# A change to a kernel

A Trainium2 kernel in Tile for eight cores. Each change is traced through the code before it is run; then its result is given, and at the end why.

## The inputs

From the reference program:

~~~python
kernel_name = 'mk_adj_resnorm_d2_adj_r2_f175dc'
_drawn_inputs = setup_float32
def setup_float32(seed: int=0):
    np.random.seed(seed)
    _w = jnp.asarray
    def _rec_inputs():
        import jax
        import jax.numpy as jnp
        _gk = jax.random.key(0)
        x = 7.22e-05 + 1 * jax.random.normal(jax.random.fold_in(_gk, 1), (4096, 256), jnp.float32)
        _w = (1.0 + jnp.arange(4096, dtype=jnp.float32)) ** (-0.5)
        _w = _w / _w.mean()
        _pij = jnp.clip(0.00195312 * _w[:, None] * _w[None, :], 0.0, 1.0)
        _a = jax.random.uniform(jax.random.fold_in(_gk, 2), (4096, 4096)) < _pij
        _a = jnp.logical_or(_a, jnp.eye(4096, dtype=bool))
        _af = _a.astype(jnp.float32)
        _af = _af * jax.random.uniform(jax.random.fold_in(_gk, 3), (4096, 4096), jnp.float32, 0.05, 1)
        adj = _af
        return (x, adj)
    x, adj = _rec_inputs()
    def _L0_gnn_setup():
        import jax, jax.numpy as jnp
        import numpy as np
        N, NFEAT, NHID = (8192, 256, 256)
        def _gc_layer(x, adj, W):
            support = adj @ x
            h = jnp.concatenate([x, support], axis=1)
            return h @ W
        key = jax.random.key(0)
        k1, k2, k3, k4 = jax.random.split(key, 4)
        x = jax.random.normal(k1, (N, NFEAT), dtype=jnp.float32)
        adj = jax.random.uniform(k2, (N, N), dtype=jnp.float32)
        stdv1 = 1.0 / np.sqrt(NHID)
        W1 = jax.random.uniform(k3, (2 * NFEAT, NHID), dtype=jnp.float32, minval=-stdv1, maxval=stdv1)
        W2 = jax.random.uniform(k4, (2 * NHID, NHID), dtype=jnp.float32, minval=-stdv1, maxval=stdv1)
        return {'x': x, 'adj': adj, 'W1': W1, 'W2': W2}
    _L0_gnn_all = _L0_gnn_setup()
    _L0_gnn_in = {k: v for k, v in _L0_gnn_all.items() if k in ('W1', 'W2')}
    del _L0_gnn_all
    def _L1_gnn_setup():
        import jax, jax.numpy as jnp
        import numpy as np
        N = 4096
        D_IN = 256
        D_OUT = 256
        EDGE_P = 0.004
        def _xavier_uniform(key, fan_in, fan_out):
            bound = np.sqrt(6.0 / (fan_in + fan_out))
            return jax.random.uniform(key, (fan_in, fan_out), jnp.float32, -bound, bound)
        key = jax.random.key(0)
        kx, ks, kw, ku = jax.random.split(key, 4)
        x = jax.random.normal(kx, (N, D_IN), dtype=jnp.float32)
        S = (jax.random.uniform(ks, (N, N), dtype=jnp.float32) < EDGE_P).astype(jnp.float32)
        W = _xavier_uniform(kw, D_IN, D_OUT)
        U = _xavier_uniform(ku, D_OUT, D_OUT)
        return {'x': x, 'S': S, 'W': W, 'U': U}
    _L1_gnn_all = _L1_gnn_setup()
    _L1_gnn_in = {k: v for k, v in _L1_gnn_all.items() if k in ('W', 'U')}
    del _L1_gnn_all
    return {'x': x, 'adj': adj, 'L0_gnn_W1': _L0_gnn_in['W1'], 'L0_gnn_W2': _L0_gnn_in['W2'], 'L1_gnn_W': _L1_gnn_in['W'], 'L1_gnn_U': _L1_gnn_in['U']}
def setup_float32(seed=0):
    import zlib
    import numpy as np
    out = dict(_drawn_inputs(seed))
    spreads = {}
    factors = {}
    for name, (base, spread) in spreads.items():
        noise = np.random.default_rng([zlib.crc32(name.encode()), seed]).standard_normal(out[name].shape)
        drawn = base * np.exp(spread * noise) if base else spread * noise
        out[name] = jnp.asarray(drawn.astype(out[name].dtype))
    for name, factor in factors.items():
        out[name] = (out[name] * factor).astype(out[name].dtype)
    return out
def setup_inputs():
    return {k: jnp.asarray(v).astype(jnp.bfloat16) for k, v in setup_float32(0).items()}
~~~

## The kernel

This version passes the check below. Lines that stand in the diff are not repeated here, as marked.

~~~python
import contextlib
import concourse.bass as bass
import concourse.tile as tile
from concourse import mybir
from concourse.masks import make_identity
BF = mybir.dt.bfloat16
# ... lines 7 to 12 stand in the diff
def input_shard_spec():
    return {"adj": (("core_a", "core_b", "hbm"), None)}
def kernel(tc, ins, outs):
    nc = tc.nc
    x, adj, out = ins["x"], ins["adj"], outs[0]
    pid_sp = nc.sync.partition_id()
    pid_dve = nc.vector.partition_id()
    with contextlib.ExitStack() as st:
        const = st.enter_context(tc.tile_pool(name="const", bufs=1))
# ... lines 22 to 28 stand in the diff
        make_identity(nc, ident[:])
        mhalf = const.tile([128, 2], F32, name="mhalf")
# ... lines 31 to 64 stand in the diff
        Am = const.tile([128, 2, 256], BF, name="Am")
# ... lines 66 to 83 stand in the diff
                nc.tensor.matmul(p[:], selfT[:, f, t * 128:(t + 1) * 128], W[:, f, :], start=(f == 0), stop=False)
# ... lines 85 to 192 stand in the diff
                    for f in range(2):
                        nc.tensor.matmul(p[:, g, :], Am[:, f, g * 128:(g + 1) * 128], x1T[:, t, f, :],
                                         start=(f == 0), stop=(f == 1))
                nc.scalar.copy(out=qT[:, t], in_=p[:])
                p = po.tile([128, 256], F32, name="hrp", tag="o")
# ... lines 198 to 224 stand in the diff
                    nc.vector.tensor_copy(out=x1T[:, t], in_=tp[:])
                    inc = cc.remote_dma_broadcast_einops(X1T[t], x1T[:, t], remote_sem=cc.sems[t],
                                                         repeat="R p f i -> S p R f i")
                    cc.wait_inc(cc.sems[t], inc, acquire=[X1T[t]])
                def hr_send(h):
# ... lines 230 to 245 stand in the diff
                q_hr(0)
                rows2(3)
                x1_send(2)
                q_hr(1)
                x1_send(3)
                q_hr(2)
# ... lines 252 to 346 stand in the diff
~~~

## The check

Each version is built for the chip and then run in the instruction-level simulator with its race detector on. The run must end, and the outputs must be finite and agree with the reference within bounds. A version can fail by a data race, a semaphore race, a deadlock, NaN or inf, wrong values, a read of memory that it has not written, or a refusal by the build. The simulator fills memory that was never written with NaN and refuses most reads of bytes that still belong to an earlier tile. Tile gives a tile its slot at its first write; tiles of one tag take their slots in the order in which the code first writes them, while other ready work may be reordered; a deadlock over slots is found when the kernel is built.

## Change 1, to the kernel above

~~~diff
--- before.py
+++ after.py
@@ -7,6 +7,7 @@
 F32 = mybir.dt.float32
 ALU = mybir.AluOpType
 ACTF = mybir.ActivationFunctionType
+ENG = mybir.EngineType
 NEG = -1.0e30
 EPS = 1e-5
 GROUPS = [list(range(8))]
@@ -22,7 +23,7 @@
         big = st.enter_context(tc.tile_pool(name="big", bufs=1))
         work = st.enter_context(tc.tile_pool(name="work", bufs=2))
         small = st.enter_context(tc.tile_pool(name="small", bufs=4))
-        pa = st.enter_context(tc.tile_pool(name="pa", bufs=4, space=bass.MemoryType.PSUM))
+        pa = st.enter_context(tc.tile_pool(name="pa", bufs=2, space=bass.MemoryType.PSUM))
         pt = st.enter_context(tc.tile_pool(name="pt", bufs=2, space=bass.MemoryType.PSUM))
         po = st.enter_context(tc.tile_pool(name="po", bufs=2, space=bass.MemoryType.PSUM))
         ident = const.tile([128, 128], BF, name="ident")
@@ -31,34 +32,18 @@
         nc.vector.memset(mhalf[:], -0.5)
         A = [big.tile([128, 2, 4096], BF, name="A%d" % h, tag="abuf", bufs=2) for h in range(2)]
         X = [big.tile([128, 16, 256], BF, name="X%d" % h, tag="xx%d" % h) for h in range(2)]
+        AT = big.tile([128, 32, 512], BF, name="AT")
+        MB = big.tile([128, 4, 4096], BF, name="MB")
+        H1p = [big.tile([128, 2, 8, 256], BF, name="H1%d" % h, tag="h1%d" % h) for h in range(2)]
+        H1 = [H1p[s // 2][:, s % 2] for s in range(4)]
+        X1p = [big.tile([128, 2, 8, 2, 128], BF, name="X1T%d" % h, tag="xx%d" % h) for h in range(2)]
+        X1T = [X1p[c // 2][:, c % 2] for c in range(4)]
+        HR = [big.tile([128, 8, 2, 256], BF, name="HR%d" % h, tag="hr%d" % h) for h in range(2)]
         xl = const.tile([128, 4, 256], BF, name="xl")
         W1 = const.tile([128, 4, 256], BF, name="W1")
         W2 = const.tile([128, 4, 256], BF, name="W2")
         Wt = const.tile([128, 2, 256], BF, name="Wt")
         Ut = const.tile([128, 2, 256], BF, name="Ut")
-        def load_a(eng, h, c0, c1):
-            eng.dma_start(out=A[h][:, :, c0:c1],
-                          in_=adj[h * 256:(h + 1) * 256, c0:c1].rearrange("(t p) j -> p t j", p=128))
-        def load_x(eng, c0, c1):
-            eng.dma_start(out=X[c0 // 2048][:, c0 % 2048 // 128:((c1 - 1) % 2048 + 1) // 128, :], in_=x[c0:c1, :].rearrange("(k p) f -> p k f", p=128))
-        with tc.manual_schedule(engines={mybir.EngineType.SP}):
-            cuts = [0, 512, 1024, 2048, 3072, 4096]
-            for c0, c1 in zip(cuts[:-1], cuts[1:]):
-                load_a(nc.sync, 0, c0, c1)
-                load_x(nc.sync, c0, c1)
-            nc.sync.dma_start(out=xl[:], in_=x[bass.ds(pid_sp * 512, 512), :].rearrange("(t p) f -> p t f", p=128))
-            nc.sync.dma_start(out=W1[:], in_=ins["L0_gnn_W1"].rearrange("(k p) f -> p k f", p=128))
-            for c in range(4):
-                load_a(nc.sync, 1, c * 1024, (c + 1) * 1024)
-            nc.sync.dma_start(out=W2[:], in_=ins["L0_gnn_W2"].rearrange("(k p) f -> p k f", p=128))
-            nc.sync.dma_start(out=Wt[:], in_=ins["L1_gnn_W"].rearrange("(k p) f -> p k f", p=128))
-            nc.sync.dma_start(out=Ut[:], in_=ins["L1_gnn_U"].rearrange("(k p) f -> p k f", p=128))
-        AT = big.tile([128, 32, 512], BF, name="AT")
-        MB = big.tile([128, 4, 4096], BF, name="MB")
-        H1 = [big.tile([128, 8, 2, 256], BF, name="H1%d" % h, tag="h1%d" % h) for h in range(2)]
-        X1p = [big.tile([128, 2, 8, 2, 128], BF, name="X1T%d" % h, tag="xx%d" % h) for h in range(2)]
-        X1T = [X1p[c // 2][:, c % 2] for c in range(4)]
-        HR = [big.tile([128, 8, 2, 256], BF, name="HR%d" % h, tag="hr%d" % h) for h in range(2)]
         UT = const.tile([128, 2, 256], BF, name="UT")
         WT = const.tile([128, 2, 256], BF, name="WT")
         V = const.tile([128, 2, 256], BF, name="V")
@@ -66,18 +51,32 @@
         y1 = const.tile([128, 4, 256], F32, name="y1")
         x1b = const.tile([128, 4, 256], BF, name="x1b")
         ob = const.tile([128, 4, 256], BF, name="ob")
-        hl = const.tile([128, 4, 256], BF, name="hl")
-        hr = const.tile([128, 4, 256], BF, name="hr")
+        hl = const.tile([128, 4, 256], BF, name="hl", tag="hl")
         xlT = const.tile([128, 2, 512], BF, name="xlT")
         hlT = const.tile([128, 2, 512], BF, name="hlT")
         x1T = const.tile([128, 4, 2, 128], BF, name="x1T")
         qT = const.tile([128, 4, 2, 128], BF, name="qT")
-        def transpose_rows(src, dst, t0, nt):
-            tp = pt.tile([128, 2, nt, 128], BF, name="tpr", tag="tp")
-            for f in range(2):
-                for t in range(nt):
-                    nc.tensor.transpose(tp[:, f, t, :], src[:, t0 + t, f * 128:(f + 1) * 128], ident[:])
-            nc.vector.tensor_copy(out=dst[:, :, t0 * 128:(t0 + nt) * 128].rearrange("p f (t i) -> p f t i", t=nt), in_=tp[:])
+        def after(inst, *others):
+            for o in others:
+                tc.add_manual_dep(inst.ins, o.ins.name, mybir.DependencyInfo(
+                    mybir.DependencyClass.Sync, mybir.DependencyReason.DATA), reason="dma order")
+        def load_at(h, c0, c1):
+            nc.sync.dma_start_transpose(out=AT[:, c0 // 128:c1 // 128, h * 256:(h + 1) * 256],
+                                        in_=adj[h * 256:(h + 1) * 256, c0:c1])
+        def load_x(c0, c1):
+            nc.sync.dma_start(out=X[c0 // 2048][:, c0 % 2048 // 128:((c1 - 1) % 2048 + 1) // 128, :],
+                              in_=x[c0:c1, :].rearrange("(k p) f -> p k f", p=128))
+        def load_w(dst, name):
+            return nc.sync.dma_start(out=dst[:], in_=ins[name].rearrange("(k p) f -> p k f", p=128))
+        with tc.manual_schedule(engines={ENG.SP}):
+            cuts = [0, 512, 1024, 2048, 3072, 4096]
+            for c0, c1 in zip(cuts[:-1], cuts[1:]):
+                load_at(0, c0, c1)
+                load_x(c0, c1)
+            nc.sync.dma_start(out=xl[:], in_=x[bass.ds(pid_sp * 512, 512), :].rearrange("(t p) f -> p t f", p=128))
+            load_w(W1, "L0_gnn_W1")
+            for c in range(4):
+                load_at(1, c * 1024, (c + 1) * 1024)
         def gc_rows(t, selfT, supT, W):
             p = po.tile([128, 256], F32, name="hrow", tag="o")
             for f in range(2):
@@ -85,108 +84,112 @@
             for f in range(2):
                 nc.tensor.matmul(p[:], supT[f], W[:, 2 + f, :], start=False, stop=(f == 1))
             return p
-        ev = [0]
-        def adj_T(h, k0, nk):
-            tp = pt.tile([128, nk, 2, 128], BF, name="tpa", tag="tp")
-            for kk in range(nk):
-                for t in range(2):
-                    nc.tensor.transpose(tp[:, kk, t, :], A[h][:, t, (k0 + kk) * 128:(k0 + kk + 1) * 128], ident[:])
-            dst = AT[:, k0:k0 + nk, h * 256:(h + 1) * 256].rearrange("p k (t i) -> p k t i", t=2)
-            ev[0] += 1
-            if ev[0] % 2:
-                nc.vector.tensor_copy(out=dst, in_=tp[:])
-            else:
-                nc.scalar.copy(out=dst, in_=tp[:])
-        def layernorm_stats(src, nt):
-            mv = small.tile([128, 2, 2], F32, name="mv")
-            for t in range(nt):
-                stats = small.tile([128, 6], F32, name="stats")
-                nc.vector.bn_stats(out=stats[:], in_=src[:, t, :])
-                nc.vector.bn_aggr(out=mv[:, t, :], in_=stats[:])
-            ve = small.tile([128, 2], F32, name="ve")
-            rstd = small.tile([128, 2], F32, name="rstd")
-            nc.gpsimd.tensor_scalar(out=ve[:, 0:nt], in0=mv[:, 0:nt, 1], scalar1=EPS, scalar2=None, op0=ALU.add)
-            nc.gpsimd.tensor_tensor(out=rstd[:, 0:nt], in0=ve[:, 0:nt], in1=mhalf[:, 0:nt], op=ALU.pow)
+        def transpose_rows(src, dst, t0, nt):
+            tp = pt.tile([128, 2, nt, 128], BF, name="tpr", tag="tp")
+            for f in range(2):
+                for t in range(nt):
+                    nc.tensor.transpose(tp[:, f, t, :], src[:, t0 + t, f * 128:(f + 1) * 128], ident[:])
+            nc.vector.tensor_copy(out=dst[:, :, t0 * 128:(t0 + nt) * 128].rearrange("p f (t i) -> p f t i", t=nt), in_=tp[:])
+        def ln_stats(src):
+            mv = small.tile([128, 2], F32, name="mv")
+            stats = small.tile([128, 6], F32, name="stats")
+            ve = small.tile([128, 1], F32, name="ve")
+            rstd = small.tile([128, 1], F32, name="rstd")
+            nc.vector.bn_stats(out=stats[:], in_=src)
+            nc.vector.bn_aggr(out=mv[:], in_=stats[:])
+            nc.gpsimd.tensor_scalar(out=ve[:], in0=mv[:, 1:2], scalar1=EPS, scalar2=None, op0=ALU.add)
+            nc.gpsimd.tensor_tensor(out=rstd[:], in0=ve[:], in1=mhalf[:, 0:1], op=ALU.pow)
             return mv, rstd
-        ENG = mybir.EngineType
+        def ln_apply(dst, src, mv, rstd):
+            nc.vector.tensor_scalar(out=dst, in0=src, scalar1=mv[:, 0:1], scalar2=rstd[:],
+                                    op0=ALU.subtract, op1=ALU.mult)
         with tc.manual_schedule(engines={ENG.PE, ENG.DVE, ENG.Activation, ENG.Pool}):
-            with tc.collective(replica_groups=GROUPS, shared_outs=[H1[0][:], H1[1][:]], sems=2) as cc:
+            with tc.collective(replica_groups=GROUPS, shared_outs=[h_[:] for h_ in H1p], sems=4) as cc:
                 acc1 = {}
-                def mm1(h, g):
-                    if g == 0:
-                        acc1[h] = [pa.tile([128, 256], F32, name="acc%d" % f, tag="acc") for f in range(2)]
-                    for k in range(g * 4, g * 4 + 4):
+                def mm1(h, k0, k1):
+                    if k0 == 0:
+                        acc1[h] = pa.tile([128, 2, 512], F32, name="acc1", tag="acc")
+                    for k in range(k0, k1):
                         for f in range(2):
-                            nc.tensor.matmul(acc1[h][f][:], X[k // 16][:, k % 16, f * 128:(f + 1) * 128],
+                            nc.tensor.matmul(acc1[h][:, f, 0:256], X[k // 16][:, k % 16, f * 128:(f + 1) * 128],
                                              AT[:, k, h * 256:(h + 1) * 256], start=(k == 0), stop=(k == 31))
                 def evac1(h):
                     s = work.tile([128, 2, 256], BF, name="supT", tag="supT")
-                    nc.vector.tensor_copy(out=s[:, 0, :], in_=acc1[h][0][:])
-                    nc.scalar.copy(out=s[:, 1, :], in_=acc1[h][1][:])
+                    nc.vector.tensor_copy(out=s[:, 0, :], in_=acc1[h][:, 0, 0:256])
+                    nc.scalar.copy(out=s[:, 1, :], in_=acc1[h][:, 1, 0:256])
                     return s
                 def rows1(h, s):
-                    for t in range(2):
-                        p = gc_rows(2 * h + t, xlT, [s[:, f, t * 128:(t + 1) * 128] for f in range(2)], W1)
-                        if t == 0:
-                            nc.vector.tensor_scalar(out=hl[:, 2 * h + t, :], in0=p[:], scalar1=0.0, scalar2=None, op0=ALU.max)
+                    for tt in range(2):
+                        t = 2 * h + tt
+                        p = gc_rows(t, xlT, [s[:, f, tt * 128:(tt + 1) * 128] for f in range(2)], W1)
+                        if tt == 0:
+                            nc.vector.tensor_scalar(out=hl[:, t, :], in0=p[:], scalar1=0.0, scalar2=None, op0=ALU.max)
                         else:
-                            nc.scalar.activation(hl[:, 2 * h + t, :], p[:], ACTF.Relu)
-                    inc = cc.remote_dma_broadcast_einops(H1[h][:], hl[:, 2 * h:2 * h + 2, :], remote_sem=cc.sems[h],
-                                                         repeat="R p t f -> S p R t f")
-                    cc.wait_inc(cc.sems[h], inc, acquire=[H1[h][:]])
-                adj_T(0, 0, 4)
-                for g in range(8):
-                    if g < 7:
-                        adj_T(0, g * 4 + 4, 4)
-                    mm1(0, g)
-                adj_T(1, 0, 4)
+                            nc.scalar.activation(hl[:, t, :], p[:], ACTF.Relu)
+                        inc = cc.remote_dma_broadcast_einops(H1[t], hl[:, t, :], remote_sem=cc.sems[t],
+                                                             repeat="R p f -> S p R f")
+                        cc.wait_inc(cc.sems[t], inc, acquire=[H1[t]])
+                mm1(0, 0, 32)
                 s0 = evac1(0)
+                mm1(1, 0, 8)
                 transpose_rows(xl, xlT, 0, 4)
-                adj_T(1, 4, 4)
-                mm1(1, 0)
                 rows1(0, s0)
-                for g in range(1, 8):
-                    if g < 7:
-                        adj_T(1, g * 4 + 4, 4)
-                    mm1(1, g)
-                    if g == 2:
-                        transpose_rows(hl, hlT, 0, 2)
+                mm1(1, 8, 32)
                 s1 = evac1(1)
-                for src, dst in ((Ut, UT), (Wt, WT)):
-                    tp = pt.tile([128, 2, 2, 128], BF, name="tpw", tag="tp")
-                    for a in range(2):
-                        for b in range(2):
-                            nc.tensor.transpose(tp[:, b, a, :], src[:, a, b * 128:(b + 1) * 128], ident[:])
-                    nc.scalar.copy(out=dst[:].rearrange("p b (a i) -> p b a i", a=2), in_=tp[:])
+                transpose_rows(hl, hlT, 0, 2)
                 rows1(1, s1)
+                last_x1 = cc.last_trigger
+                transpose_rows(hl, hlT, 2, 2)
+            with tc.manual_schedule(engines={ENG.SP}):
+                rest = [load_w(W2, "L0_gnn_W2"), load_w(Wt, "L1_gnn_W"), load_w(Ut, "L1_gnn_U")]
+                for t in range(3):
+                    for c in range(2):
+                        rest.append(nc.sync.dma_start(out=A[t // 2][:, t % 2, c * 2048:(c + 1) * 2048],
+                                                      in_=adj[t * 128:(t + 1) * 128, c * 2048:(c + 1) * 2048]))
+                after(rest[0], last_x1)
+            def wtr(src, dst):
+                tp = pt.tile([128, 2, 2, 128], BF, name="tpw", tag="tp")
+                for a in range(2):
+                    for b in range(2):
+                        nc.tensor.transpose(tp[:, b, a, :], src[:, a, b * 128:(b + 1) * 128], ident[:])
+                nc.scalar.copy(out=dst[:].rearrange("p b (a i) -> p b a i", a=2), in_=tp[:])
             def wprep(lT, rr, dst):
                 for a in range(2):
                     p = po.tile([128, 256], F32, name="wp", tag="o")
                     for b in range(2):
                         nc.tensor.matmul(p[:], lT[:, b, a * 128:(a + 1) * 128], rr[:, b, :], start=(b == 0), stop=(b == 1))
                     nc.scalar.copy(out=dst[:, a, :], in_=p[:])
+            def mask(t):
+                src = A[t // 2][:, t % 2, :] if t < 3 else A3[:]
+                nc.vector.tensor_scalar(out=MB[:, t, :], in0=src, scalar1=0.0, scalar2=NEG,
+                                        op0=ALU.is_le, op1=ALU.mult)
+                dcols = bass.ds(pid_dve * 512 + t * 128, 128)
+                tmp = work.tile([128, 128], F32, name="dtmp", tag="y", bufs=2)
+                nc.vector.tensor_tensor(out=tmp[:], in0=src[:, dcols], in1=ident[:], op=ALU.add)
+                nc.vector.tensor_scalar(out=MB[:, t, dcols], in0=tmp[:], scalar1=0.0, scalar2=NEG,
+                                        op0=ALU.is_le, op1=ALU.mult)
             acc2 = {}
-            def layer2(hs, t):
-                if hs == 0:
-                    acc2[t] = pa.tile([128, 2, 128], F32, name="acc2", tag="acc")
-                n = 0
+            def layer2(s, t):
+                if s == 0 and t % 2 == 0:
+                    acc2[t] = pa.tile([128, 2, 512], F32, name="acc2", tag="acc")
+                ac = acc2[t // 2 * 2]
                 for r in range(8):
-                    for s in range(2):
-                        for f in range(2):
-                            nc.tensor.matmul(acc2[t][:, f, :], H1[hs][:, r, s, f * 128:(f + 1) * 128],
-                                             AT[:, r * 4 + hs * 2 + s, t * 128:(t + 1) * 128],
-                                             start=(hs == 0 and n == 0), stop=(hs == 1 and n >= 30), skip_group_check=True)
-                            n += 1
+                    for f in range(2):
+                        nc.tensor.matmul(ac[:, t % 2, f * 128:(f + 1) * 128], H1[s][:, r, f * 128:(f + 1) * 128],
+                                         AT[:, r * 4 + s, t * 128:(t + 1) * 128],
+                                         start=(s == 0 and r == 0 and f == 0), stop=(s == 3 and r == 7), skip_group_check=True)
             sup2 = {}
             def evac2(t):
                 sup2[t] = work.tile([128, 2, 128], BF, name="sup2", tag="sup2")
-                nc.scalar.copy(out=sup2[t][:], in_=acc2[t][:])
+                nc.scalar.copy(out=sup2[t][:], in_=acc2[t // 2 * 2][:, t % 2, 0:256].rearrange("p (f i) -> p f i", f=2))
             lnp = {}
             def rows2(t):
                 p = gc_rows(t, hlT, [sup2[t][:, f, :] for f in range(2)], W2)
                 nc.vector.scalar_tensor_tensor(out=y1[:, t, :], in0=p[:], scalar=0.0, in1=xl[:, t, :],
                                                op0=ALU.max, op1=ALU.add)
-                lnp[t] = layernorm_stats(y1[:, t:t + 1, :], 1)
+                lnp[t] = ln_stats(y1[:, t, :])
+                ln_apply(x1b[:, t, :], y1[:, t, :], *lnp[t])
+            hr = const.tile([128, 4, 256], BF, name="hr", tag="hl")
             def q_hr(t):
                 p = po.tile([128, 2, 128], F32, name="qp", tag="o")
                 for g in range(2):
@@ -198,27 +201,38 @@
                 for f in range(2):
                     nc.tensor.matmul(p[:], x1T[:, t, f, :], Wt[:, f, :], start=(f == 0), stop=(f == 1))
                 nc.scalar.copy(out=hr[:, t, :], in_=p[:])
-            layer2(0, 0)
+            for t in range(4):
+                layer2(0, t)
+            for t in range(4):
+                layer2(1, t)
+            wtr(Ut, UT)
+            wtr(Wt, WT)
+            layer2(2, 0)
             wprep(UT, WT, V)
-            transpose_rows(hl, hlT, 2, 2)
-            layer2(0, 1)
+            layer2(2, 1)
             wprep(WT, V, Am)
-            layer2(0, 2)
-            layer2(0, 3)
-            for t in range(4):
-                nc.vector.tensor_scalar(out=MB[:, t, :], in0=A[t // 2][:, t % 2, :], scalar1=0.0, scalar2=NEG,
-                                        op0=ALU.is_le, op1=ALU.mult)
-            for t in range(4):
-                dcols = bass.ds(pid_dve * 512 + t * 128, 128)
-                tmp = work.tile([128, 128], F32, name="dtmp", tag="y", bufs=2)
-                nc.vector.tensor_tensor(out=tmp[:], in0=A[t // 2][:, t % 2, dcols], in1=ident[:], op=ALU.add)
-                nc.vector.tensor_scalar(out=MB[:, t, dcols], in0=tmp[:], scalar1=0.0, scalar2=NEG,
-                                        op0=ALU.is_le, op1=ALU.mult)
+            layer2(2, 2)
+            layer2(2, 3)
+            mask(0)
+            mask(1)
+            ms, mx, sp = {}, {}, {}
+            def scores(t, c):
+                if c == 0:
+                    ms[t] = big.tile([128, 4096], F32, name="ms", tag="abuf", bufs=2)
+                    mx[t] = small.tile([128, 4], F32, name="mx")
+                p = sp[t, c] = pa.tile([128, 8, 128], F32, name="scp", tag="acc")
+                for rr in range(2):
+                    rs = slice(rr * 4, rr * 4 + 4)
+                    for f in range(2):
+                        nc.tensor.matmul(p[:, rs, :], qT[:, t, f, :], X1T[c][:, rs, f, :], start=(f == 0), stop=(f == 1))
+            def ttr(t, c):
+                msv = ms[t][:].rearrange("p (r c i) -> p r c i", r=8, c=4)
+                mbv = MB[:, t, :].rearrange("p (r c i) -> p r c i", r=8, c=4)
+                nc.vector.tensor_tensor_reduce(
+                    out=msv[:, :, c, :], in0=sp[t, c][:], in1=mbv[:, :, c, :], scale=1.0, scalar=-3.0e38,
+                    op0=ALU.add, op1=ALU.max, accum_out=mx[t][:, c:c + 1])
             with tc.collective(replica_groups=GROUPS, shared_outs=[X1p[0][:], X1p[1][:], HR[0][:], HR[1][:]], sems=6) as cc:
                 def x1_send(t):
-                    mv, rstd = lnp[t]
-                    nc.vector.tensor_scalar(out=x1b[:, t, :], in0=y1[:, t, :], scalar1=mv[:, 0, 0:1],
-                                            scalar2=rstd[:, 0:1], op0=ALU.subtract, op1=ALU.mult)
                     tp = pt.tile([128, 2, 128], BF, name="tpx", tag="tp")
                     for f in range(2):
                         nc.tensor.transpose(tp[:, f, :], x1b[:, t, f * 128:(f + 1) * 128], ident[:])
@@ -230,16 +244,16 @@
                     inc = cc.remote_dma_broadcast_einops(HR[h][:], hr[:, 2 * h:2 * h + 2, :], remote_sem=cc.sems[4 + h],
                                                          repeat="R p t f -> S p R t f")
                     cc.wait_inc(cc.sems[4 + h], inc, acquire=[HR[h][:]])
-                layer2(1, 0)
+                layer2(3, 0)
                 evac2(0)
-                layer2(1, 1)
+                layer2(3, 1)
                 rows2(0)
                 evac2(1)
-                layer2(1, 2)
+                layer2(3, 2)
                 rows2(1)
                 evac2(2)
                 x1_send(0)
-                layer2(1, 3)
+                layer2(3, 3)
                 rows2(2)
                 evac2(3)
                 x1_send(1)
@@ -252,95 +266,101 @@
                 hr_send(0)
                 q_hr(3)
                 hr_send(1)
+                last_x2 = cc.last_trigger
+            A3 = big.tile([128, 4096], BF, name="A3", tag="h10")
+            for c in range(2):
+                ld = nc.sync.dma_start(out=A3[:, c * 2048:(c + 1) * 2048],
+                                       in_=adj[384:512, c * 2048:(c + 1) * 2048])
+                after(ld, last_x2)
             for t in range(4):
                 dg = AT[:, :, t * 128:(t + 1) * 128][:, bass.ds(pid_dve * 4 + t, 1), :].rearrange("p o i -> p (o i)")
                 nc.vector.tensor_tensor(out=dg, in0=dg, in1=ident[:], op=ALU.add)
-            ms, mx = {}, {}
-            def scores(t, c):
-                if c == 0:
-                    ms[t] = big.tile([128, 4096], F32, name="ms", tag="abuf", bufs=2)
-                    mx[t] = small.tile([128, 8], F32, name="mx")
-                msv = ms[t][:].rearrange("p (r c i) -> p r c i", r=8, c=4)
-                mbv = MB[:, t, :].rearrange("p (r c i) -> p r c i", r=8, c=4)
-                for rr in range(2):
-                    n = c * 2 + rr
-                    rs = slice(rr * 4, rr * 4 + 4)
-                    p = pa.tile([128, 4, 128], F32, name="scp", tag="acc")
-                    for f in range(2):
-                        nc.tensor.matmul(p[:], qT[:, t, f, :], X1T[c][:, rs, f, :], start=(f == 0), stop=(f == 1))
-                    nc.vector.tensor_tensor_reduce(
-                        out=msv[:, rs, c, :], in0=p[:], in1=mbv[:, rs, c, :],
-                        scale=1.0, scalar=(-3.0e38 if n == 0 else mx[t][:, n - 1:n]), op0=ALU.add, op1=ALU.max,
-                        accum_out=mx[t][:, n:n + 1])
+            mask(2)
             es, ls = {}, {}
+            PTs = {}
             def softmax(t):
+                m = small.tile([128, 1], F32, name="m")
+                nc.vector.tensor_reduce(out=m[:], in_=mx[t][:], axis=mybir.AxisListType.X, op=ALU.max)
                 nm = small.tile([128, 1], F32, name="nm")
-                nc.vector.tensor_scalar(out=nm[:], in0=mx[t][:, 7:8], scalar1=-1.0, scalar2=None, op0=ALU.mult)
+                nc.vector.tensor_scalar(out=nm[:], in0=m[:], scalar1=-1.0, scalar2=None, op0=ALU.mult)
                 e = work.tile([128, 4096], BF, name="e", tag="e")
                 l = small.tile([128, 4], F32, name="l")
                 for q in range(4):
                     nc.scalar.activation(e[:, q * 1024:(q + 1) * 1024], ms[t][:, q * 1024:(q + 1) * 1024], ACTF.Exp,
                                          bias=nm[:], accum_out=l[:, q:q + 1])
                 es[t], ls[t] = e, l
+                if t < 3:
+                    for g in range(4):
+                        PTs[t, g] = work.tile([128, 8, 128], BF, name="PT", tag="PT", bufs=5)
+                        nc.sync.dma_start_transpose(out=PTs[t, g][:], in_=e[:, g * 1024:(g + 1) * 1024])
             OBp = [big.tile([128, 2, 8, 256], BF, name="OB%d" % t, tag="h1%d" % t) for t in range(2)]
             OB = [OBp[t // 2][:, t % 2] for t in range(4)]
-            PTs = {}
             def tr(t, g):
-                tp = pt.tile([128, 8, 128], BF, name="tpe", tag="tp")
-                for kk in range(8):
-                    k = g * 8 + kk
-                    nc.tensor.transpose(tp[:, kk, :], es[t][:, k * 128:(k + 1) * 128], ident[:])
-                PTs[t, g] = work.tile([128, 8, 128], BF, name="PT", tag="PT", bufs=3)
-                nc.vector.tensor_tensor(out=PTs[t, g][:], in0=tp[:],
-                                        in1=AT[:, g * 8:g * 8 + 8, t * 128:(t + 1) * 128], op=ALU.mult)
+                blk = AT[:, g * 8:g * 8 + 8, t * 128:(t + 1) * 128]
+                if t < 3:
+                    src = PTs[t, g]
+                else:
+                    src = pt.tile([128, 8, 128], BF, name="tpe", tag="tp")
+                    for kk in range(8):
+                        k = g * 8 + kk
+                        nc.tensor.transpose(src[:, kk, :], es[t][:, k * 128:(k + 1) * 128], ident[:])
+                    PTs[t, g] = work.tile([128, 8, 128], BF, name="PT", tag="PT", bufs=5)
+                nc.vector.tensor_tensor(out=PTs[t, g][:], in0=src[:], in1=blk, op=ALU.mult)
             ot = {}
-            def post(t, cc):
+            def post(t):
                 rl = small.tile([128, 1], F32, name="rl")
                 ll = small.tile([128, 1], F32, name="ll")
                 nc.vector.tensor_reduce(out=ll[:], in_=ls[t][:], axis=mybir.AxisListType.X, op=ALU.add)
                 nc.vector.reciprocal(out=rl[:], in_=ll[:])
-                y = work.tile([128, 1, 256], F32, name="y", tag="y", bufs=2)
-                nc.vector.scalar_tensor_tensor(out=y[:, 0, :], in0=ot[t][:], scalar=rl[:], in1=x1b[:, t, :], op0=ALU.mult, op1=ALU.add)
-                mv, rstd = layernorm_stats(y, 1)
-                return y, mv, rstd
-            def post2(t, cc, y, mv, rstd):
-                nc.vector.tensor_scalar(out=ob[:, t, :], in0=y[:, 0, :], scalar1=mv[:, 0, 0:1], scalar2=rstd[:, 0:1],
-                                        op0=ALU.subtract, op1=ALU.mult)
-                inc = cc.remote_dma_broadcast_einops(OB[t], ob[:, t, :], remote_sem=cc.sems[t],
-                                                     repeat="R p f -> S p R f")
-                cc.wait_inc(cc.sems[t], inc, acquire=[OB[t]])
-                nc.sync.dma_start(out=out[:, :].rearrange("(r t p) f -> t p r f", t=4, p=128)[t], in_=OB[t])
+                y = work.tile([128, 256], F32, name="y", tag="y", bufs=2)
+                nc.vector.scalar_tensor_tensor(out=y[:], in0=ot[t][:], scalar=rl[:], in1=x1b[:, t, :], op0=ALU.mult, op1=ALU.add)
+                return y, ln_stats(y[:])
+            def post2(t, y, st_):
+                ln_apply(ob[:, t, :], y[:], *st_)
             with tc.collective(replica_groups=GROUPS, shared_outs=[o_[:] for o_ in OBp], sems=4) as cc:
-                scores(0, 0)
-                scores(1, 0)
-                scores(0, 1)
-                scores(0, 2)
-                scores(0, 3)
+                def send_out(t):
+                    inc = cc.remote_dma_broadcast_einops(OB[t], ob[:, t, :], remote_sem=cc.sems[t],
+                                                         repeat="R p f -> S p R f")
+                    cc.wait_inc(cc.sems[t], inc, acquire=[OB[t]])
+                    nc.sync.dma_start(out=out[:, :].rearrange("(r t p) f -> t p r f", t=4, p=128)[t], in_=OB[t])
+                for t, c in ((0, 0), (0, 1), (0, 2), (0, 3)):
+                    scores(t, c)
+                    ttr(t, c)
                 softmax(0)
-                queue = [(1, 1), (1, 2), (1, 3)] + [(t, c) for t in (2, 3) for c in range(4)]
+                queue = [(t, c) for t in (1, 2, 3) for c in range(4)]
                 def fill():
                     if queue:
                         t, c = queue.pop(0)
                         scores(t, c)
+                        ttr(t, c)
                         if c == 3:
                             softmax(t)
+                            if t == 1:
+                                mask(3)
+                fill()
                 fill()
                 tr(0, 0)
                 pend = None
                 for t in range(4):
                     ot[t] = po.tile([128, 256], F32, name="o", tag="o")
                     for g in range(4):
+                        fill()
                         if g < 3:
                             tr(t, g + 1)
                         elif t < 3:
                             tr(t + 1, 0)
-                        fill()
                         for kk in range(8):
                             k = g * 8 + kk
                             nc.tensor.matmul(ot[t][:], PTs[t, g][:, kk, :], HR[(k % 4) // 2][:, k // 4, k % 2, :],
                                              start=(k == 0), stop=(k == 31))
                         if g == 0 and t > 0:
-                            pend = post(t - 1, cc)
+                            pend = post(t - 1)
                         if g == 1 and t > 0:
-                            post2(t - 1, cc, *pend)
-                post2(3, cc, *post(3, cc))
+                            post2(t - 1, *pend)
+                            if t == 2:
+                                send_out(0)
+                                send_out(1)
+                            if t == 3:
+                                send_out(2)
+                post2(3, *post(3))
+                send_out(3)
~~~

### Trace

1. The hunks in order.
   - `ENG` moves to the top.
   - `pa` goes from `bufs=4` to `bufs=2`.
   - `AT`, `MB`, `H1p`, `X1p`, `HR` are declared earlier; `H1` becomes four views; `load_a` gives way to `load_at` (DMA transposes on SP).
   - `hl` gets tag `hl`, later shared by `hr`.
   - `adj_T` goes; layernorm becomes per-row `ln_stats`/`ln_apply`.
   - The first collective has four sends and `sems=4`.
   - `A` is loaded late for t=0..2, and `A3` (tag `h10`) serves t=3.
   - `mask`, `layer2(s, t)`, two-bank `acc1`/`acc2`/`scp`, `ttr`.
   - `PT` has `bufs=5`, filled by DMA transposes for t<3; output sends are delayed.

2. PSUM. `acc1` and `acc2` `[128, 2, 512]` F32 and `scp` `[128, 8, 128]` F32 are each 4096 B, two banks. `pa` takes 2×2=4 banks, `pt` 2 (2048 B at most), `po` 2: eight in all. Each `scores` matmul writes 4×128=512 fp32, one bank. `ttr` reads two banks at once, and the Trainium skill's Advanced Engine Details page says one instruction may read several PSUM banks.

3. Accumulation flags. `acc1` keeps f=0 and f=1 in separate banks, each with its own `start=(k == 0)`. `acc2` puts both f halves of one t in one bank; `start=(s == 0 and r == 0 and f == 0)` fires once per bank. The skill's PSUM page says that matmul clears the bits of the whole bank, so the f=1 columns find clear bits and overwrite, and s=1..3 add. A second start would have wiped f=0; there is none.

4. Slots of tag `acc`. `acc1[0]`, `acc1[1]`, then `acc2[0]` (after `evac1(0)`) and `acc2[2]` (after `evac1(1)`). `scp` (0,0) needs `acc2[0]`, released by `evac2(1)`. Every release precedes its taker on each engine. `evac2(0)` reads bank 0 while `layer2(3,1)` writes bank 1 of that tile: different banks.

5. Layout of `AT`. `adj_T` gave `AT[p, k, i] = adj[i, k*128+p]`. `load_at(0, 512, 1024)` writes `AT[:, 4:8, 0:256]` from rows 0..255, columns 512..1023, the blocked transpose of 2-byte data; HWDGE issues it and its 512-byte runs are 32-byte aligned. `layer2` pairs `H1[s][:, r]` with `AT[:, r * 4 + s, ...]`: global row r·512+s·128, as sent by core r for t=s.

6. Do transposes collide with each other or with sends? All are issued on `nc.sync`, one stream. The first send, in `rows1(0, s0)`, is traced after every `load_at`; Tile serializes transposes against remote-DMA sends. The last PT transposes come from `softmax(2)`. Counting `fill`: two before the loop, four at t=0 up to (2,1); (2,3) pops at t=1, g=1. `send_out(0)` comes at t=2, g=1. Locally the sends are later. Writes arriving from a faster core during a slower core's transposes can be part of the skill's hang condition on silicon; the printed check does not show that it models this.

7. `hl`/`hr` in one slot. The first write of `hr` is in `q_hr(0)`; the readers of `hl` are four broadcasts and two `transpose_rows`, the last before the first collective closes. `hr` waits for their release, and none of them depends on `q_hr`.

8. Tag `abuf`. `A[0]` is read by `mask(0)`, `mask(1)`; `A[1][:, 0]` by `mask(2)`. `A[1][:, 1]` is never written, and `src = A[t // 2][:, t % 2, :] if t < 3 else A3[:]` never reads it. `ms[0]` takes the slot of `A[0]`, `ms[1]` that of `A[1]` after `mask(2)`, `ms[2]` that of `ms[0]` after the four Exps of `softmax(0)`. No link goes backwards.

9. Tag `h10`: `H1p[0]`, `A3`, `OBp[0]`. All are 8192 B. `A3` loads after `last_x2` and after `layer2` has finished with `H1p[0]`. `OBp[0]` is named in `shared_outs` before `mask(3)` is traced. Can it be handed to peers too early, or wait for ever? A tile's release depends on all accessors, `mask(3)` included, so peers cannot get it early. `mask(3)` runs after `softmax(1)` at t=0, g=1, on DVE. Before it DVE needs `tr(0,0)` and thus the first PT transposes; those need `softmax(0)` only. Pool work after the collective's entry begins with `ln_stats` in `post(0)` at t=1, later than `mask(3)`. A cycle would need a PT transpose to wait for the ready signal of `OBp[0]`. No printed line makes that edge; how the ready signal is ordered is unseen. `MB[:, 3]` is written before `ttr(3, 0)`, which pops at t=1, g=2.

10. Tag `PT`, five slots. `softmax(0)` fills four. (1,0) takes the fifth; (1,1), (1,2), (1,3) follow the matmuls of (0,0), (0,1), (0,2); (2,0) follows (0,3); (2,3) follows (1,2). Those waits sit on SP. The next SP work that matters is the out DMA at t=2, so PE is never held by something queued behind them. (3,0), first written by DVE at t=2, g=3, needs (1,3), consumed at t=1. `e` for t=2 needs the t=0 transposes done, which they are before t=0's matmuls end. `tr` in place reads and writes the same elements. `tr(1,0)` at t=0, g=3 follows `softmax(1)`, so the key exists.

11. Space, in bytes. `big`: 32768 (abuf) + 16384 (xx) + 32768 (AT) + 32768 (MB) + 16384 (h1) + 16384 (hr) = 147456. `const`: 256 + 32 + 6144 + 6144 + 4096 + 14336 = 31008. `work`: 16384 (e) + 10240 (PT) + 2048 + 1024 + 2048 = 31744. `small`: ten tags × 4 × 32 = 1280 with 32-byte padding. Sum 211488, against 224−16, about 208 KiB. It fits by about 1,300 B.

12. The remaining vector code. `mx[t]` has all four columns written before `tensor_reduce`; `scalar=-3.0e38` seeds each. `mv[:, 0:1]` and `rstd[:]` are F32 `[128, 1]`. `post` returns `(y, (mv, rstd))`, matching `post2`. Output order: sends 0 and 1 at t=2, 2 at t=3, 3 at the end, each after its `post2`. `ot[2]` takes the slot of `ot[0]`, freed by `post(0)` at t=1. The diagonal add into `AT` follows every `layer2` read.

13. `after(rest[0], last_x1)` and `after(ld, last_x2)` make SP wait for an earlier trigger that needs nothing from those loads: no cycle. The internals of `cc.last_trigger` are not printed.

14. Weighing. No certain fault appears. The riskiest new access is `OBp[0]` taking the slot of `A3` while `mask(3)` is still to run; the release that depends on all accessors closes it, together with `mask(3)` preceding any Pool work or send that could need it. What remains is a deadlock through unseen ordering of the ready signal, and the narrow space margin. The forecast is that the version should pass.

Verdict before the run: it passes the check (chance of passing: 69 in 100).

### Result

The version deadlocked.

~~~text
concourse.bass_interp.DeadlockException: Deadlock detected!
Tile OB0_825 (needed by I-827, InstRemoteDMABroadcastHostgenTriggerAnt from kernel.py::320) is waiting for a slot of tag 'h10' of pool 'big' (bufs=1); all of that tag's slots are held by A3_814.
If the tiles on a line above must be live at the same time, raise bufs= for their tag or give some of them another tag.
Core 0, ins I-828, InstRegisterAlu from kernel.py::320 deadlocked waiting for instruction I-827, InstRemoteDMABroadcastHostgenTriggerAnt from kernel.py::320 to start in instruction I-828
Core 0, ins I-866, InstDmaTransposeAnt from kernel.py::295 deadlocked waiting for instruction I-827, InstRemoteDMABroadcastHostgenTriggerAnt from kernel.py::320 to start in instruction I-866
Core 0, ins I-868, InstDmaTransposeAnt from kernel.py::295 deadlocked waiting for instruction I-827, InstRemoteDMABroadcastHostgenTriggerAnt from kernel.py::320 to start in instruction I-868
Core 0, ins I-868, InstDmaTransposeAnt from kernel.py::295 deadlocked waiting for instruction I-866, InstDmaTransposeAnt from kernel.py::295 to start in instruction I-868
Core 0, ins I-870, InstDmaTransposeAnt from kernel.py::295 deadlocked waiting for instruction I-868, InstDmaTransposeAnt from kernel.py::295 to start in instruction I-870
Core 0, ins I-887, InstTensorTensor from kernel.py::308 deadlocked waiting for instruction I-866, InstDmaTransposeAnt from kernel.py::29
~~~

## Trying a fix

`OB0_825`, needed by I-827 (line 320, likely the third collective's ready signal), waits for the `h10` slot that `A3_814` holds. I-866 (295), a PT transpose of `softmax(0)`, waits for I-827, since Tile serializes transposes against remote sends. I-887 (308), the product in `tr(0, 0)`, is held in turn; its message is cut inside the I-866 name. On DVE, kept in program order, `mask(3)` comes after `tr(0, 0)` and `tr(0, 1)`, at the fourth `fill()`. `A3` is released only after `mask(3)`, so the ring closes. Step 9 described it but denied its transpose edge. The change's late `mask(3)` set it off. The last read of `A3` has to precede the first PT transpose. Moving `mask(3)` beside `mask(2)` does that and needs no bytes; a separate 8192 B slot exceeds step 11's margin of about 1,300 B. `OBp[1]` follows only `H1p[1]`, finished before the collective.

~~~diff
--- before.py
+++ after.py
@@ -277,4 +277,5 @@
                 nc.vector.tensor_tensor(out=dg, in0=dg, in1=ident[:], op=ALU.add)
             mask(2)
+            mask(3)
             es, ls = {}, {}
             PTs = {}
@@ -336,6 +337,4 @@
                         if c == 3:
                             softmax(t)
-                            if t == 1:
-                                mask(3)
                 fill()
                 fill()
~~~

`mask(3)` now needs only the `A3` loads, which wait for `last_x2` and the release of `H1p[0]`; no PT transpose stands before it. `A3` can then be released, I-827 can start and the transposes follow. No tile or byte is added, and `MB[:, 3]` is still written before `ttr(3, 0)`. The risk is a later cycle between PT slots and sends, or a value or race fault that the deadlock hid. Chance of passing: 77 in 100.

The patched version failed with a data race.

~~~text
   bass_rust.RaceCondition: Serialization hazard on a cycle of cores: each core sends the next a remote DMA, all can be in flight at once, and on each core one crossbar transpose can be in flight together with the DMA that arrives and the one it sends.
   core 0 > core 1: I-831 (complete once core 1's semaphore $255 >= 40); core 1's transpose I-927 (complete once core 1's semaphore $111 >= 80)
   core 1 > core 0: I-831 (complete once core 0's semaphore $255 >= 34); core 0's transpose I-1020 (complete once core 0's semaphore $114 >= 80)
~~~

### A second try, on top of the first

The first cause was right: the slot deadlock is gone, and a hazard that it hid shows. I-831 is a remote DMA that cores 0 and 1 send each other, likely the third collective's ready signal. Core 1's I-927 and core 0's I-1020 are crossbar transposes, likely those that `softmax` issues for `PTs` at `t < 3`. All are traced after that entry. Starting them behind the core's own trigger does not show that its signal has arrived, at core 1's `$255` 40 or core 0's 34, nor that the peer's has. Both cores can transpose inside the exchange, so step 6's local order was insufficient. `if t < 3:` with its SP transposes set this off. A repair must keep transposes out of the exchange. The `t == 3` path through TensorE has no crossbar use, so every row takes it. `load_at` stays: it precedes every send.

~~~diff
--- before.py
+++ after.py
@@ -291,20 +291,13 @@
                                          bias=nm[:], accum_out=l[:, q:q + 1])
                 es[t], ls[t] = e, l
-                if t < 3:
-                    for g in range(4):
-                        PTs[t, g] = work.tile([128, 8, 128], BF, name="PT", tag="PT", bufs=5)
-                        nc.sync.dma_start_transpose(out=PTs[t, g][:], in_=e[:, g * 1024:(g + 1) * 1024])
             OBp = [big.tile([128, 2, 8, 256], BF, name="OB%d" % t, tag="h1%d" % t) for t in range(2)]
             OB = [OBp[t // 2][:, t % 2] for t in range(4)]
             def tr(t, g):
                 blk = AT[:, g * 8:g * 8 + 8, t * 128:(t + 1) * 128]
-                if t < 3:
-                    src = PTs[t, g]
-                else:
-                    src = pt.tile([128, 8, 128], BF, name="tpe", tag="tp")
-                    for kk in range(8):
-                        k = g * 8 + kk
-                        nc.tensor.transpose(src[:, kk, :], es[t][:, k * 128:(k + 1) * 128], ident[:])
-                    PTs[t, g] = work.tile([128, 8, 128], BF, name="PT", tag="PT", bufs=5)
+                src = pt.tile([128, 8, 128], BF, name="tpe", tag="tp")
+                for kk in range(8):
+                    k = g * 8 + kk
+                    nc.tensor.transpose(src[:, kk, :], es[t][:, k * 128:(k + 1) * 128], ident[:])
+                PTs[t, g] = work.tile([128, 8, 128], BF, name="PT", tag="PT", bufs=5)
                 nc.vector.tensor_tensor(out=PTs[t, g][:], in0=src[:], in1=blk, op=ALU.mult)
             ot = {}
~~~

Only the `load_at` transposes remain, and the first ready signal waits for them, so no core transposes while its own send is in flight. PSUM stays at eight banks: `tpe` is 2048 B in `pt`. `e` and `PT` slots are freed in program order, and no byte is added. The remaining risk is a value fault or another race, in `load_at`, the `A3` load or the delayed sends, that the first two failures hid. Chance of passing: 80 in 100.

The patched version passed the check.

The pass fits the cause: no crossbar transpose of `e` is left to meet the third collective's signals. It does not show whether the early `mask(3)` is still needed, and no chip ran it. The patch cures the fault, giving up the DMA transposes of `e`. Opening the collective after the last of them might keep them. That also corrects "has to precede": the first PT transpose need not follow `mask(3)` then. The second message gives no source lines: that I-831 belongs to the entry and that I-927 and I-1020 are transposes of `e` is inferred from their numbers, next to I-827 at line 320 and after I-866 at line 295.

## Why change 1 failed

Two rules decide the case.

First, entering `tc.collective` issues a trigger that already needs the slots of the tiles in `shared_outs`, and DMA transposes traced later wait for it. So no earlier holder of such a slot may have its last reader behind one of those transposes on an in-order engine.

Second, the Trainium skill's Debugging Trainium Hangs page counts a remote write that only raises a semaphore like one that carries data. A cycle of cores is dangerous when each has a transpose in flight together with the write that arrives and the one it sends. Waiting for one's own trigger is a local order and does not end the write at the peer. Moving `mask(3)` therefore opened the ring over slots and left this hazard.

Before the change neither could arise: `h10` passed from `H1[0]` straight to `OBp[0]`, and TensorE transposed `e`, with no crossbar transpose near a collective.

On a chip. The build stops while the instructions are being ordered, so no program exists and nothing reaches a chip.

The trace in hindsight. Step 9 posed the right question and closed it wrongly: "No printed line makes that edge; how the ready signal is ordered is unseen." Step 6 had already written that "Tile serializes transposes against remote-DMA sends", but applied it only to `rows1` and `send_out`: "Locally the sends are later". `shared_outs` names `OBp` before `softmax(0)` is traced, so treating the entry as a remote signal that uses its tiles gave the edge before the run.

Step 9 also said of the first PT transposes that "those need `softmax(0)` only", which is false: they wait for the trigger too. It named only `tr(0,0)` ahead of `mask(3)`; `tr(0, 1)` is ahead as well. Step 14 repeated the error in "`mask(3)` preceding any Pool work or send that could need it".

Step 6 named the hang condition for silicon and set it aside because "the printed check does not show that it models this". The second run shows that the check does. The exchange of signals at the entry met that condition, whatever the place of the data sends. The patched version has no crossbar transpose after that entry.

To carry over. When a buffer in `shared_outs` takes a one-slot tag from another tile, count the entry of `tc.collective` as needing that slot and as a remote send that later DMA transposes wait for. Check that the old tile's last reader does not stand behind such a transpose on an in-order engine. Then check that remote writes, data or entry signals, cannot close a cycle of cores in which each core has a crossbar transpose in flight together with the write that arrives and the one it sends: waiting for one's own trigger does not exclude it. The page's condition for a cycle of SEngines has to be checked too.
